# A change to a kernel

A Trainium2 kernel in raw Bass. Each change is traced through the code before it is run; then its result is given, and at the end why.

## The inputs

From the reference program:

~~~python
kernel_name = 'mk_gnn_preln_d2_gnn_r8_8cc54d'
~~~

The reference program's inputs, by name, type and shape:

~~~text
x: float32 [12500, 64]
src: int32 [212500]
dst: int32 [212500]
edge_attr_64: float32 [212500, 64]
L0_gnn_W1: float32 [64, 128]
L0_gnn_b1: float32 [128]
L0_gnn_W2: float32 [128, 64]
L0_gnn_b2: float32 [64]
L0_gnn_bn_gamma: float32 [64]
L0_gnn_bn_beta: float32 [64]
L1_gnn_W1: float32 [64, 64]
L1_gnn_b1: float32 [64]
L1_gnn_W2: float32 [64, 64]
L1_gnn_b2: float32 [64]
L1_gnn_ln_w: float32 [1]
L1_gnn_ln_b: float32 [1]
~~~

## The kernel

This version passes the check below. Parts that the changes do not touch are left out, as marked.

~~~python
from contextlib import ExitStack
import concourse.bass as bass
from concourse import mybir
ALU = mybir.AluOpType
ACT = mybir.ActivationFunctionType
F32 = mybir.dt.float32
I32 = mybir.dt.int32
F16 = mybir.dt.float16
BF16 = mybir.dt.bfloat16
FP8 = mybir.dt.float8e4
X = mybir.AxisListType.X
ds = bass.ds
P = 128
F = 64
FE = F + 1
HID = 128
PN = 125
W = 128
NT = 10
SUB = 5
NSUB = PN // SUB
XC = 3 * F + 2
AP_STEP = 4
NSLOT = 4
# ... lines 25 to 27 left out
NA = 4
NBANK = 4
TURN_GAP = 2.6
DENSE = (50, 67, 67)
# ... lines 32 to 37 left out
NCH = 4
def make_plan(k, D, built, groups, with_gather, at0):
# ... lines 40 to 42 left out
    pe, act, dve, sp, pool = [], [], [], [], []
    seq = []
    if k == 0:
        seq = [("built", w) for w in built]
    else:
        old = [w for w in range(D) if w not in built]
        n_b = 0
        for q in range(D):
            if n_b < len(built) and q >= 3 and (q - 2) * len(built) >= n_b * (D - 4):
                seq.append(("built", built[n_b]))
                n_b += 1
            else:
                seq.append(("loaded", old.pop(0)))
        assert not old and n_b == len(built)
    b = at0["b"]
    for q, (kind, w) in enumerate(seq):
        last = None
        if kind == "built":
# ... lines 61 to 92 left out
    for u, (due, kind, v) in enumerate(use):
        t = max(due, t + TURN_GAP)
        turn[kind, v] = u
        pe.append((t, "turn", u))
        dve.append((t + 2.1, "add", u))
    pe, act, dve, sp = ([(kind, v) for _, kind, v in sorted(e)] for e in (pe, act, dve, sp))
    gats = [n for n, g in enumerate(groups) if g in with_gather]
    return dict(D=D, seq=seq, built=built, groups=groups, gats=gats, gat_of={n: i for i, n in enumerate(gats)},
                use=[(kind, v) for _, kind, v in use], turn=turn, pe=pe, act=act, dve=dve, sp=sp, **at0)
def kernel_body(nc, x, src, dst, edge, W01, b01, W02, b02, gamma, beta,
                          W11, b11, W12, b12, ln_w, ln_b, out):
    N = x.shape[0]
    E = src.shape[0]
    J = N // PN
    G = E // (P * NT)
    R = (E - G * P * NT) // 2
    assert N == J * PN and 1 < R <= P and E == G * P * NT + 2 * R and PN == NSUB * SUB
    NG = G + 1
    JF = J * F
    JC = J // NCH
    assert J % NCH == 0 and J % 2 == 0 and J % AP_STEP == 0 and J // AP_STEP == NSUB
    D0, D1 = DENSE[0], DENSE[1]
    assert D1 == DENSE[2] and RED < D0 < D1
    QG = [(PN * d * (E // N) - MARGIN) // (P * NT) for d in DENSE]
    G0 = QG[0]
    KC = J * SUB
    NB0 = D0 * NSUB
    NBLD = (D0 + D1 - D0 + RED) * NSUB
    NC = (NBLD + P - 1) // P
    NROW = E // P
    NRB = (NROW + P - 1) // P
    SHIFT = RED * NSUB
    assert KC <= 512 and NROW * P <= E and NC * P <= 2048
    pe, act, dve, pool, sp = nc.tensor, nc.scalar, nc.vector, nc.gpsimd, nc.sync
    engines = [pe, act, dve, pool, sp]
    with ExitStack() as ctx:
        def sb(name, shape, dt=F32):
            return ctx.enter_context(nc.sbuf_tensor(name, shape, dt))
        def sem(name):
            return ctx.enter_context(nc.semaphore(name))
        tables = [nc.dram_tensor(f"table{k}", [N, 3 * F], BF16, kind="Internal").ap() for k in range(3)]
        deg_dram = nc.dram_tensor("deg_dram", [1, N], F32, kind="Internal").ap()
# ... lines 135 to 141 stand in the diff
        o_g = o_e + NEDGE * n_e
        o_S = o_g + NSLOT * NT * 3 * F // 2
        o_oh = o_S + NS * NT * W // 2
        n_oh = KC // 2
        o_ob = o_oh + NOH * n_oh
        n_ob = (PN + 1) // 2
        o_v = o_ob + NOH * n_ob
        o_q = o_v + 2 * F
        AR = o_q + 2 * FE
        acc = sb("acc", [P, N + W])
        arena = sb("arena", [P, AR])
        X1 = arena[:, 0:JF]
        C = arena[:, o_A:o_A + JF]
        H = arena[:, o_A + JF:o_A + 2 * JF]
        assert 2 * JF == NA * n_A and JF <= o_A and 2 * J <= AR - o_v
        mean = arena[:, o_v:o_v + J]
        var = arena[:, o_v + J:o_v + 2 * J]
        pst = arena[:, o_e:o_e + (J + 7) // 8 * F].rearrange("p (c f) -> p c f", f=F)
        srcT = sb("srcT", [P, NT, G - G0], I32)
# ... lines 161 to 163 left out
        iota1 = sb("iota1", [P, KC], F16)
        iota0 = sb("iota0", [P, W], F16)
        src_l = sb("src_l", [P, 2], I32)
        dst_l = sb("dst_l", [P, 2], I32)
        dstb_l = sb("dstb_l", [P, 1], I32)
        rel_l = sb("rel_l", [P, 5])
        relh_l = sb("relh_l", [P, 2], F16)
        base = sb("base", [1, NG], I32)
        iota = sb("iota", [P, W])
        rowid = sb("rowid", [P, 1], I32)
# ... lines 174 to 187 left out
        dis = sb("dis", [P, J])
        dis2 = sb("dis2", [P, J])
# ... lines 190 to 193 left out
        cnt = sb("cnt", [P, D1])
        run_i = sb("run_i", [P, NC], I32)
        run_f = sb("run_f", [P, 5, NC])
        first_f = sb("first_f", [P, NRB])
        run_first = sb("run_first", [P, NRB], I32)
        flag = sb("flag", [1, 1], I32)
        bad = sb("bad", [1, 2])
        g_src = sb("g_src", [P, NT], I32)
        g_dst = sb("g_dst", [P, NT], I32)
        g_cur = sb("g_cur", [P, NT])
        psum = ctx.enter_context(nc.psum_tensor("psum", [P, 8, 512], F32))
        ps_b = [psum[:, i, 0:KC] for i in range(NBANK)]
        ps_v = [psum[:, i, 0:3 * F + 1] for i in (4, 7)]
        ps_q = psum[:, 5, 0:3 * FE]
        ps_g = psum[:, 6, 0:W]
# ... lines 209 to 212 left out
        Xs = arena[:, 0:o_A].bitcast(BF16).rearrange("p (j x) -> p j x", x=XC)
        Xp = [Xs[:, :, i * F:(i + 1) * F] for i in range(3)]
        def part(o, k, n):
            return arena[:, o + k * n:o + (k + 1) * n]
        def A(k):
            return part(o_A, k, n_A).bitcast(FP8).rearrange("p (j d) -> p j d", d=P)
        def oh(k):
            return part(o_oh, k, n_oh).bitcast(F16)
        def ob(k):
            return part(o_ob, k, n_ob).bitcast(F16)[:, 0:PN]
        def ebuf(k, i=0):
            return part(o_e + k * n_e, i, NT * FE)
        def e3(k):
            upper = part(o_e, k, n_e).bitcast(BF16)[:, 1:2 * n_e:2]
            return upper.rearrange("p (s t f) -> p t s f", s=3, t=NT)
        def gbuf(n):
            return part(o_g, n, NT * 3 * F // 2).bitcast(BF16).rearrange("p (t f) -> p t f", f=3 * F)
        def sbuf(n):
            return part(o_S, n, NT * W // 2).bitcast(BF16).rearrange("p (t w) -> p t w", w=W)
        def vbuf(k):
            return part(o_v, k, F)
        def qbuf(k):
            return part(o_q, k, FE)
        order0 = []
        for n in range(max(G0, NG - G0)):
            order0 += [g for g in (G0 + n, n) if (g < NG if g >= G0 else n < G0) and (g != n or n < G0)]
        assert sorted(order0) == list(range(NG))
        l_src, l_dst, l_small, l_w, l_first = sem("l_src"), sem("l_dst"), sem("l_small"), sem("l_w"), sem("l_first")
# ... lines 241 to 247 stand in the diff
        v_tile, v_bad, v_flag = (sem(n) for n in ("v_tile", "v_bad", "v_flag"))
        p_turn, v_turn = sem("p_turn"), sem("v_turn")
        v_seq = sem("v_seq")
        v_mean, k_cen, v_cen, a_sq, v_var, a_sd, v_nrm = (
            sem(n) for n in ("v_mean", "k_cen", "v_cen", "a_sq", "v_var", "a_sd", "v_nrm"))
        a_spl, v_spl = sem("a_spl"), sem("v_spl")
        p_loop, a_loop, v_loop = sem("p_loop"), sem("a_loop"), sem("v_loop")
        v_set, a_dsq = sem("v_set"), sem("a_dsq")
        v_oh, p_bld, a_ev, p_app, v_fold = (sem(n) for n in ("v_oh", "p_bld", "a_ev", "p_app", "v_fold"))
        v_S, v_rest1, v_rest2, p_q, v_fq, p_win, v_add = (
            sem(n) for n in ("v_S", "v_rest1", "v_rest2", "p_q", "v_fq", "p_win", "v_add"))
        d_gat = [sem(f"d_gat{i}") for i in range(NSLOT)]
        d_edg = [sem(f"d_edg{i}") for i in range(NEDGE)]
        d_cnt = [sem(f"d_cnt{i}") for i in range(NA)]
        st_cnt = [sem(f"st_cnt{i}") for i in range(NA)]
        v_pass = sem("v_pass")
        p_hid, a_hid, p_up, v_up, p_sum, v_part = (
            sem(n) for n in ("p_hid", "a_hid", "p_up", "v_up", "p_sum", "v_part"))
        v_dis, a_dis, v_bnc, a_bsq, v_bvar, a_bsd, v_x1, v_w12 = (
            sem(n) for n in ("v_dis", "a_dis", "v_bnc", "a_bsq", "v_bvar", "a_bsd", "v_x1", "v_w12"))
        p_node, v_node = sem("p_node"), sem("v_node")
        v_fm, a_fsq, v_fv, a_fsd, v_fb, a_fin, v_out = (
            sem(n) for n in ("v_fm", "a_fsq", "v_fv", "a_fsd", "v_fb", "a_fin", "v_out"))
        t_src, t_dst, t_edg, t_gat, t_gd, t_cur, t_S, t_mm, t_add, t_end, t_go = (
            sem(n) for n in ("t_src", "t_dst", "t_edg", "t_gat", "t_gd", "t_cur", "t_S", "t_mm", "t_add", "t_end",
                             "t_go"))
        tally = {"seq": 0, "sum": 0}
        def V(ins):
            tally["seq"] += 1
            ins.then_inc(v_seq, 1)
            dve.wait_ge(v_seq, tally["seq"])
        edge_g = edge[0:G * P * NT, :].rearrange("(g p t) f -> g p t f", p=P, t=NT)
        edge_r = edge[G * P * NT:E, :].rearrange("(p t) f -> p t f", t=2)
        src_g = src[0:G * P * NT].rearrange("(g p t) -> g p t", p=P, t=NT)
        dst_g = dst[0:G * P * NT].rearrange("(g p t) -> g p t", p=P, t=NT)
        src_r = src[G * P * NT:E].rearrange("(p t) -> p t", t=2)
        dst_r = dst[G * P * NT:E].rearrange("(p t) -> p t", t=2)
        dst_row = dst[0:NROW * P].rearrange("(t e) -> t e", e=P)
        blocks = [(b, min(P, G - b)) for b in range(0, G, P)]
        NB = len(blocks)
        EG = P * NT
        NE = NC * P
        o_run = 2 * NB * EG
        assert o_run + 3 * NE <= N + W and 2 * NE <= o_run
# ... lines 292 to 297 stand in the diff
        o_t = o_w + 2 * NB * EG
        rel_r, src_r1 = (part(o_t, i, NE) for i in range(2))
        iota_s = part(o_t + 2 * NE, 0, NE // 2).bitcast(F16)
        less = [part(o_t, i, NE // 2).bitcast(BF16) for i in range(2)]
        onesb = part(o_t, 2, NE // 2).bitcast(BF16)[:, 0:P]
        iota_si = part(o_t, 0, NE).bitcast(I32)
        assert o_t + 2 * NE + NE // 2 <= o_v
        def by_run(t):
            return t.rearrange("p (c e) -> p c e", e=P)
        def per_run(t):
            return t.rearrange("p (c a) -> p c a", a=1).broadcast_to([P, NC, P])
        N_RAW = NB * 16
        N_SMALL = 5 * 16
        N_W = 12 * 16
        xv = x.rearrange("(j p) f -> p j f", p=PN)
        x1v = x1_dram.rearrange("(p j) f -> p (j f)", p=PN)
        outv = out.rearrange("(j p) f -> p j f", p=PN)
        assert 4 * NB <= 10
        nt_b = min(NT, 512 // G)
        turns = [(t0, min(nt_b, NT - t0)) for t0 in range(0, NT, nt_b)]
# ... lines 318 to 327 stand in the diff
        chunk = [(c * JC, (c + 1) * JC) for c in range(NCH)]
        def sp_load():
            for b in range(NRB):
                r = min(P, NROW - b * P)
                sp.dma_start(run_first[0:r, b:b + 1], dst_row[b * P:b * P + r, 0:1],
                             allow_slow_non_contiguous=True).then_inc(l_first, 16)
            for k, a, s in ((1, src, l_src), (0, dst, l_dst)):
                for b, (g0, r) in enumerate(blocks):
                    sp.dma_start(raw(k, b, r).bitcast(I32),
                                 a[g0 * EG:(g0 + r) * EG].rearrange("(g e) -> g e", e=EG)).then_inc(s, 16)
            sp.dma_start(base[0:1, 0:G], dst[0:G * EG].rearrange("(g e) -> e g", e=EG)[0:1, :],
                         allow_slow_non_contiguous=True).then_inc(l_small, 16)
            last = dst[G * EG:G * EG + 1].rearrange("(a b) -> a b", a=1)
            sp.dma_start(base[0:1, G:NG], last).then_inc(l_small, 16)
            sp.dma_start(src_l[0:R, :], src_r).then_inc(l_small, 16)
            sp.dma_start(dst_l[0:R, :], dst_r).then_inc(l_small, 16)
            sp.dma_start(dstb_l[0:R, :], last.broadcast_to([R, 1])).then_inc(l_small, 16)
            for t, a in ((w01[:, :], W01), (w02[:, :], W02), (w11[0:F, :], W11), (w12[0:F, :], W12),
                         (w11[F:F + 1, :], b11.rearrange("(a b) -> a b", a=1)),
                         (w12b[F:F + 1, :], b12.rearrange("(a b) -> a b", a=1))):
                sp.dma_start(t, a).then_inc(l_w, 16)
            sp.dma_start(b01c[:, :], b01.rearrange("(a b) -> a b", b=1)).then_inc(l_w, 16)
            for i, a in enumerate((b02, gamma, beta)):
                sp.dma_start(rows[:, i, :], a.rearrange("(a b) -> a b", a=1).broadcast_to([P, F])).then_inc(l_w, 16)
            for i, a in enumerate((ln_w, ln_b)):
                sp.dma_start(lnwb[:, i:i + 1],
# ... lines 354 to 360 stand in the diff
            act.wait_ge(l_dst, N_RAW)
            for b, (g0, r) in enumerate(blocks):
                act.copy(relf[b], raw(0, b, r).bitcast(I32)).then_inc(a_raw, 1)
        def act_runs():
            act.wait_ge(d_run, 2 * NC * 16)
# ... lines 366 to 382 stand in the diff
            dve.memset(epst[:, :], EPS)
            V(dve.memset(mm[:, :], 0.0))
            dve.memset(ones[:, :], 1.0)
            dve.memset(onesb[:, :], 1.0)
            V(dve.tensor_scalar(ident[:, :], iota[:, 0:P], rowf[:, 0:1], None, ALU.is_equal))
            dve.tensor_copy(identb[:, :], ident[:, :])
            dve.tensor_scalar(idscale[:, :], ident[:, :], 1.0 / SCALE, None, ALU.mult).then_inc(v_ident, 1)
            dve.wait_ge(v_ident, 1)
            bound, late, limit = run_f[:, 0, :], run_f[:, 3, :], run_f[:, 2, :]
            V(dve.tensor_copy(bound, run_i[:, :]))
            V(dve.tensor_scalar(late, bound, float(NB0), None, ALU.is_ge))
            V(dve.scalar_tensor_tensor(out=bound, in0=late, scalar=-float(SHIFT), in1=bound,
# ... lines 395 to 408 left out
        def pe_first_rows():
            for b in range(NRB):
                pe.wait_ge(v_less, b + 1)
                for q in range(0, NE, 512):
                    m = min(512, NE - q)
# ... lines 414 to 416 left out
        def dve_rows():
            dve.wait_ge(p_less, NRB)
            got = ps_r.rearrange("p b n -> p (b n)")[:, 0:NE]
# ... lines 420 to 449 left out
        def dve_keys():
# ... lines 451 to 453 left out
            it = iota[:, :].rearrange("p (a e) -> p a e", a=1).broadcast_to([P, NC, P])
# ... lines 455 to 482 left out
        def dve_edge_lists():
# ... lines 484 to 497 left out
            V(dve.tensor_scalar(mm[:, 0:1], mm[:, 14:15], float(W - 1), None, ALU.is_gt))
# ... lines 499 to 525 left out
                for b0, m in keyrows:
                    pe.wait_ge(v_turn, n - 1)
                    for b in range(m):
                        t = pe.transpose(ps_t[n % 2][:, b * P:(b + 1) * P], mat[:, (b0 + b) * P:(b0 + b + 1) * P],
                                         ident[:, :])
                    t.then_inc(p_turn, 1)
                    n += 1
        def dve_turn_keys():
            n = 2 * NTU
            for tgt in (keyT, modT):
                for b0, m in keyrows:
                    dve.wait_ge(p_turn, n + 1)
                    dve.tensor_copy(tgt[:, b0 * P:(b0 + m) * P], ps_t[n % 2][:, 0:m * P]).then_inc(v_turn, 1)
# ... lines 539 to 547 stand in the diff
                if c % 2:
                    dve.wait_ge(v_mean, k * NCH + c + 1)
                    dve.tensor_tensor(v3(H, j0, j1), v3(X1, j0, j1), bc_f(mean, j0, j1),
                                      ALU.subtract).then_inc(v_cen, 1)
            for c, (j0, j1) in enumerate(chunk):
                dve.wait_ge(a_sq, k * NCH + c + 1)
                dve.tensor_reduce(var[0:PN, j0:j1], v3(C, j0, j1), X, ALU.add).then_inc(v_var, 1)
            for c, (j0, j1) in enumerate(chunk):
                dve.wait_ge(a_sd, k * NCH + c + 1)
                V(dve.reciprocal(var[0:PN, j0:j1], var[0:PN, j0:j1]))
                if k == 1:
                    V(dve.tensor_tensor(var[0:PN, j0:j1], var[0:PN, j0:j1], dis[0:PN, j0:j1], ALU.mult))
                dve.scalar_tensor_tensor(out=v3(H, j0, j1), in0=v3(H, j0, j1), scalar=0.0, in1=bc_f(var, j0, j1),
                                         op0=ALU.max, op1=ALU.mult).then_inc(v_nrm, 1)
        def pool_norm(k):
            for c, (j0, j1) in enumerate(chunk):
                if c % 2 == 0:
                    pool.wait_ge(v_mean, k * NCH + c + 1)
                    pool.tensor_tensor(v3(H, j0, j1), v3(X1, j0, j1), bc_f(mean, j0, j1),
                                       ALU.subtract).then_inc(k_cen, 1)
        def act_norm(k):
            for c, (j0, j1) in enumerate(chunk):
                if c % 2:
                    act.wait_ge(v_cen, k * (NCH // 2) + c // 2 + 1)
                else:
                    act.wait_ge(k_cen, k * (NCH // 2) + c // 2 + 1)
                act.activation(C[0:PN, j0 * F:j1 * F], H[0:PN, j0 * F:j1 * F], ACT.Square).then_inc(a_sq, 1)
            for c, (j0, j1) in enumerate(chunk):
                act.wait_ge(v_var, k * NCH + c + 1)
                act.activation(var[0:PN, j0:j1], var[0:PN, j0:j1], ACT.Sqrt, bias=epst[0:PN, 0:1],
                               scale=1.0 / F).then_inc(a_sd, 1)
        def act_split(k, i, c):
            j0, j1 = chunk[c]
            if i == 0:
                act.wait_ge(v_nrm, k * NCH + c + 1)
            else:
                act.wait_ge(v_spl, k * 2 * NCH + (i - 1) * NCH + c + 1)
            act.copy(Xp[i][0:PN, j0:j1, :], v3(H if i == 0 else C, j0, j1)).then_inc(a_spl, 1)
        def dve_split(k, i, c):
            j0, j1 = chunk[c]
            dve.wait_ge(a_spl, k * 3 * NCH + i * NCH + c + 1)
            if i < 2:
                dve.tensor_tensor(v3(C, j0, j1), v3(H if i == 0 else C, j0, j1), Xp[i][0:PN, j0:j1, :],
                                  ALU.subtract).then_inc(v_spl, 1)
# ... lines 592 to 601 stand in the diff
        def pe_self_loops(k):
            pe.wait_ge(v_nrm, (k + 1) * NCH)
            for c, j0, j1 in loops:
                if c >= 2 and c % 2:
                    pe.wait_ge(v_loop, (k - 1) * L_DVE + (c - 2) // 2 + 1)
                elif c >= 2:
                    pe.wait_ge(a_loop, (k - 1) * L_ACT + (c - 2) // 2 + 1)
                for j in range(j0, j1):
                    t = pe.transpose(ps_h[c % 2][0:F, (j - j0) * PN:(j - j0 + 1) * PN],
                                     H[0:PN, j * F:(j + 1) * F], ident[0:PN, 0:PN])
                t.then_inc(p_loop, 1)
        def loop_got(c, j0, j1):
            return ps_h[c % 2][0:F, 0:(j1 - j0) * PN].rearrange("f (j p) -> f j p", p=PN)
# ... lines 615 to 624 left out
        def dve_enter(k):
            if k == 0:
                for q in range(NEDGE):
                    V(dve.memset(ebuf(q).rearrange("p (t f) -> p t f", f=FE)[:, :, F:FE], 1.0))
                dve.wait_ge(k_zero, 1)
# ... lines 630 to 632 left out
            if k < 2:
                dve.memset(Xs[0:PN, :, 3 * F:3 * F + 1], 1.0).then_inc(v_set, 1)
        def pe_enter(k):
            pe.wait_ge(a_spl, (k + 1) * 3 * NCH)
# ... lines 637 to 640 left out
        def act_enter(k):
            if k == 1:
                act.activation(acc[F:F + 1, 0:N], acc[F:F + 1, 0:N], ACT.Sqrt,
# ... lines 644 to 646 left out
        def pool_enter(k):
            pool.wait_ge(st_tab, tab_done(k))
        def sp_enter(k):
            sp.wait_ge(a_spl, (k + 1) * 3 * NCH)
            if k > 0:
                sp.wait_ge(p_loop, k * len(loops))
                for i in range(NA):
# ... lines 654 to 656 left out
        for k in range(3):
            built = (range(D0), range(D0 - RED, D1), ())[k]
# ... lines 659 to 666 left out
        got_cnt, kept_before, kept, n_got, n_kept = {}, {}, [], [0] * NA, [0] * NA
        last_b = {}
        for k in range(3):
            pl = plans[k]
            for i, n in enumerate(pl["gats"]):
                slot = (pl["g0"] + i) % NSLOT
                count[slot] += 16 * shape(pl["groups"][n])[1]
                gat_sum[k, n] = count[slot]
            b = pl["b"]
            for q, (kind, w) in enumerate(pl["seq"]):
                slot = (pl["d0"] + q) % NA
                kept_before[k, q] = n_kept[slot]
                if kind == "built":
                    n_kept[slot] += 16
                    b += NSUB
                    last_b[k, q] = b
                else:
                    n_got[slot] += 16
                    got_cnt[k, q] = n_got[slot]
            kept.append(list(n_kept))
        def dve_pass(k):
            pl = plans[k]
            fe = FE if k == 0 else F
            for kind, v in pl["dve"]:
                if kind == "oh":
# ... lines 692 to 694 left out
                    dve.tensor_scalar(oh(v % NOH), iota1[:, :], keyT[:, v:v + 1], None,
                                      ALU.is_equal).then_inc(v_oh, 1)
                elif kind == "S":
# ... lines 698 to 701 left out
                    if g < G:
                        rel = relT[:, :, g:g + 1].broadcast_to([P, NT, W])
                        it = iota0[:, :].rearrange("p (a w) -> p a w", a=1).broadcast_to([P, NT, W])
                        dve.tensor_tensor(S, rel, it, ALU.is_equal).then_inc(v_S, 1)
                    else:
                        rel = relh_l[0:R, :].rearrange("p (t a) -> p t a", a=1).broadcast_to([R, 2, W])
                        it = iota0[0:R, :].rearrange("p (a w) -> p a w", a=1).broadcast_to([R, 2, W])
                        dve.tensor_tensor(S[0:R, 0:2, :], rel, it, ALU.is_equal).then_inc(v_S, 1)
                elif kind in ("rest1", "rest2"):
                    parts, nt = shape(pl["groups"][v])
                    e, i = v % NEDGE, 0 if kind == "rest1" else 1
# ... lines 713 to 720 left out
                elif kind == "fold_q":
# ... lines 722 to 727 left out
                elif kind == "fold_v":
# ... lines 729 to 737 left out
                elif kind == "add":
# ... lines 739 to 743 left out
                    if kind_u == "grp":
                        g = pl["groups"][n]
                        b = dve.value_load(base[0:1, g:g + 1], min_val=0, max_val=N - 1)
                        win, got = acc[0:fe, ds(b, W)], ps_g[0:fe, :]
                    else:
                        w = pl["seq"][n][1]
                        win, got = acc[0:F, w * PN:(w + 1) * PN], ps_g[0:F, 0:PN]
                    dve.tensor_tensor(win, win, got, ALU.add).then_inc(v_add, 1)
            dve.wait_ge(v_add, pl["u0"] + len(pl["use"]))
        def pe_pass(k):
# ... lines 754 to 756 left out
            for kind, v in pl["pe"]:
                if kind == "bld":
# ... lines 759 to 763 left out
                elif kind == "app":
                    q, i = v
                    n = pl["d0"] + q
                    slot = n % NA
                    if i == 0:
                        if pl["seq"][q][0] == "built":
                            pe.wait_ge(a_ev, last_b[k, q])
                        else:
                            pe.wait_ge(d_cnt[slot], got_cnt[k, q])
                        if n >= 2:
                            pe.wait_ge(v_fold, n - 1)
                    for j in range(i * AP_STEP, (i + 1) * AP_STEP):
                        last = pe.matmul(ps_v[n % 2][0:PN, 0:xc], A(slot)[0:PN, j, 0:PN], Xs[0:PN, j, 0:xc],
                                         start=(j == 0), stop=(j == J - 1))
                    if i == NSUB - 1:
                        last.then_inc(p_app, 1)
                elif kind == "grp":
# ... lines 781 to 792 left out
                    if gathered:
                        slot = (pl["g0"] + pl["gat_of"][v]) % NSLOT
                        pe.wait_ge(d_gat[slot], gat_sum[k, v])
                        to = ps_q.rearrange("p (s f) -> p s f", s=3)[:, :, 0:F]
                        for t in range(nt):
                            last = pe.matmul(to, S[0:parts, t, :],
                                             gbuf(slot)[0:parts, t, :].rearrange("p (s f) -> p s f", s=3),
                                             start=(k > 0 and t == 0), stop=(t == nt - 1))
                    last.then_inc(p_q, 1)
                elif kind == "turn":
# ... lines 803 to 815 left out
        def act_pass(k):
            pl = plans[k]
            for kind, (b, q, i) in pl["act"]:
                n = pl["d0"] + q
                slot = n % NA
                if i == 0:
                    if n >= NA:
                        act.wait_ge(p_app, n - NA + 1)
                    if kept_before[k, q]:
                        act.wait_ge(st_cnt[slot], kept_before[k, q])
                act.wait_ge(p_bld, b + 1)
                act.activation(A(slot)[0:PN, :, i * SUB:(i + 1) * SUB],
                               ps_b[b % NBANK][0:PN, :].rearrange("p (j r) -> p j r", r=SUB), ACT.Copy,
                               scale=SCALE, saturate=False).then_inc(a_ev, 1)
        def pool_gather(k, i):
# ... lines 831 to 833 left out
            slot = (pl["g0"] + i) % NSLOT
            for t in range(nt):
                idx = srcT[:, t, g - G0:g - G0 + 1] if g < G else src_l[0:R, t:t + 1]
                pool.indirect_dma_start(
                    out=gbuf(slot)[0:parts, t, :], out_offset=None, in_=tables[k],
                    in_offset=bass.IndirectOffsetOnAxis(ap=idx, axis=0)).then_inc(d_gat[slot], 16)
# ... lines 840 to 843 left out
                    pool.wait_ge(p_q, pl["f0"] + pl["gats"][i - NSLOT] + 1)
                pool_gather(k, i)
        def sp_pass(k):
            pl = plans[k]
            for kind, v in pl["sp"]:
                if kind == "edges":
                    g = pl["groups"][v]
                    parts, nt = shape(g)
                    if v >= NEDGE:
                        sp.wait_ge(p_q, v - NEDGE + 1)
                    to = ebuf(v % NEDGE).rearrange("p (t f) -> p t f", f=FE)
                    sp.dma_start(to[0:parts, 0:nt, 0:F], edge_g[g] if g < G else edge_r).then_inc(d_edg[v % NEDGE], 16)
# ... lines 856 to 862 stand in the diff
                    slot = n % NA
                    if v >= NA:
# ... lines 865 to 871 stand in the diff
            dve.wait_ge(v_fold, plans[k]["d0"] + DENSE[k])
            dve.tensor_reduce(mm[0:PN, 15:16], cnt[0:PN, 0:DENSE[k]], X, ALU.add).then_inc(v_chk, 1)
            dve.wait_ge(p_sum, SUM_CHECK[k])
            V(dve.tensor_scalar(bad[0:1, 1:2], ps_s[0:1, 0:1], SCALE * QG[k] * EG, None, ALU.is_equal))
            V(dve.tensor_scalar(bad[0:1, 1:2], bad[0:1, 1:2], -1.0, 1.0, ALU.mult, ALU.add))
            V(dve.tensor_tensor(bad[0:1, 0:1], bad[0:1, 0:1], bad[0:1, 1:2], ALU.max))
            dve.tensor_copy(flag[:, :], bad[0:1, 0:1]).then_inc(v_flag, 1)
        def pe_check(k):
            pe.wait_ge(v_chk, k + 1)
            pe.matmul(ps_s[0:1, 0:1], mm[0:PN, 15:16], ones[0:PN, 0:1], start=True, stop=True).then_inc(p_sum, 1)
        SUM_CHECK = (2, 5)
        SUM_BN = (3, 4)
        SUM_GN = (6, 7)
        def slow_begin(k):
            if k == 0:
                dve.memset(acc[:, :], 0.0).then_inc(t_cur, 1)
# ... lines 888 to 905 left out
        def slow_group(k, g, parts, nt):
# ... lines 907 to 922 left out
            for t in range(nt):
                pool.indirect_dma_start(
                    out=gb[0:parts, t, :], out_offset=None, in_=tables[k],
# ... lines 926 to 949 left out
            with nc.Fori(0, (N + W - 1) // W, 1, engines=[pe.engine, dve.engine]) as w:
                cur = g_cur[0:parts, 0:nt].rearrange("p (t a) -> p t a", a=1).broadcast_to([parts, nt, W])
                it = iota[0:parts, :].rearrange("p (a w) -> p a w", a=1).broadcast_to([parts, nt, W])
# ... lines 953 to 968 left out
                dve.tensor_scalar(g_cur[0:parts, 0:nt], g_cur[0:parts, 0:nt], float(W), None,
                                  ALU.subtract).then_inc(t_cur, 1)
                win = acc[0:rows_a, ds(w * W, W)]
                dve.tensor_tensor(win, win, ps_g[0:rows_a, 0:W], ALU.add).then_inc(t_add, 1)
# ... lines 973 to 1002 left out
        hbuf = [H[:, i * 500:(i + 1) * 500] for i in range(3)]
        hid = [(j, min(J, j + JH)) for j in range(0, J, JH)]
# ... lines 1005 to 1036 left out
        def dve_perceptron():
            dve.wait_ge(l_w, N_W)
            for c in range(NU):
                a = hid[2 * c][0]
                last = min(2 * c + 1, NH - 1)
                j1 = hid[last][1]
                dve.wait_ge(p_up, last + 1)
                dve.tensor_tensor(v3(C, a, j1), ps_t[c % 2][0:PN, 0:(j1 - a) * F].rearrange("p (j f) -> p j f", f=F),
                                  bc_row(rows[0:PN, 0, :], j1 - a), ALU.add).then_inc(v_up, 1)
                dve.wait_ge(v_up, c + 1)
                V(dve.tensor_reduce(pst[0:PN, c, :], C[0:PN, a * F:j1 * F].rearrange("p (j f) -> p f j", f=F), X,
                                    ALU.add))
        def sp_degrees():
# ... lines 1050 to 1064 stand in the diff
            V(dve.tensor_tensor(dis2[0:PN, :], dis[0:PN, :], dis[0:PN, :], ALU.mult))
        def act_degrees():
            act.wait_ge(v_dis, 1)
            act.activation(dis[0:PN, :], dis[0:PN, :], ACT.Sqrt).then_inc(a_dis, 1)
        def pe_node_sum(n, *terms):
            for i, t in enumerate(terms):
                last = pe.matmul(ps_s[0:PN, 0:n], ones[0:PN, 0:PN], t, start=(i == 0), stop=(i == len(terms) - 1))
            last.then_inc(p_sum, 1)
        def dve_batch_norm():
            dve.tensor_reduce(st[0:PN, 3, :], pst[0:PN, 0:NU, :].rearrange("p c f -> p f c"), X,
                              ALU.add).then_inc(v_part, 1)
            dve.wait_ge(p_sum, SUM_BN[0])
            V(dve.tensor_scalar(st[0:PN, 0, :], ps_s[0:PN, 0:F], 1.0 / N, None, ALU.mult))
            for c, (j0, j1) in enumerate(chunk):
                dve.tensor_tensor(v3(C, j0, j1), v3(C, j0, j1), bc_row(st[0:PN, 0, :], JC),
                                  ALU.subtract).then_inc(v_bnc, 1)
            for c, (j0, j1) in enumerate(chunk):
                dve.wait_ge(a_bsq, c + 1)
                V(dve.tensor_reduce(pst[0:PN, c, :], H[0:PN, j0 * F:j1 * F].rearrange("p (j f) -> p f j", f=F), X,
                                    ALU.add))
            dve.tensor_reduce(st[0:PN, 3, :], pst[0:PN, 0:NCH, :].rearrange("p c f -> p f c"), X,
                              ALU.add).then_inc(v_part, 1)
            dve.wait_ge(p_sum, SUM_BN[1])
            dve.tensor_scalar(st[0:PN, 2, :], ps_s[0:PN, 0:F], 1.0 / N, None, ALU.mult).then_inc(v_bvar, 1)
# ... lines 1089 to 1091 left out
            dve.wait_ge(k_xb, 1)
            for c, (j0, j1) in enumerate(chunk):
                V(dve.tensor_tensor(v3(C, j0, j1), v3(C, j0, j1), bc_row(st[0:PN, 2, :], JC), ALU.mult))
                dve.tensor_tensor(v3(X1, j0, j1), v3(X1, j0, j1), v3(C, j0, j1), ALU.add).then_inc(v_x1, 1)
            dve.wait_ge(v_x1, NCH)
            V(dve.tensor_scalar(w12a[:, :], w12[0:F, :], GW, None, ALU.mult))
            dve.scalar_tensor_tensor(out=w12b[0:F, :], in0=w12[0:F, :], scalar=1.0 - GW, in1=w12a[:, :],
                                     op0=ALU.mult, op1=ALU.add).then_inc(v_w12, 1)
        def pe_batch_norm():
            pe.wait_ge(v_part, 1)
            pe_node_sum(F, st[0:PN, 3, :])
            pe.wait_ge(v_part, 2)
            pe_node_sum(F, st[0:PN, 3, :])
        def act_batch_norm():
            for c, (j0, j1) in enumerate(chunk):
                act.wait_ge(v_bnc, c + 1)
                act.activation(H[0:PN, j0 * F:j1 * F], C[0:PN, j0 * F:j1 * F], ACT.Square).then_inc(a_bsq, 1)
            act.wait_ge(v_bvar, 1)
            act.activation(st[0:PN, 2, :], st[0:PN, 2, :], ACT.Sqrt, bias=epst[0:PN, 0:1]).then_inc(a_bsd, 1)
# ... lines 1111 to 1117 stand in the diff
            pe.wait_ge(v_pass, k + 1)
            pe.wait_ge(a_dsq, 1)
            pe.wait_ge(v_w12, 1)
            for c, (j0, j1) in enumerate(nodes):
                if c >= 2:
                    pe.wait_ge(v_node, (k - 1) * NN + c - 1)
                for j in range(j0, j1):
                    t = pe.matmul(ps_t[c % 2][0:PN, (j - j0) * F:(j - j0 + 1) * F], acc_j[0:F + 1, j, :], wt[:, :],
                                  start=True, stop=True)
                t.then_inc(p_node, 1)
        def node_got(c):
            j0, j1 = nodes[c]
            return ps_t[c % 2][0:PN, 0:(j1 - j0) * F].rearrange("p (j f) -> p j f", f=F)
        done_by = [next(c for c, (j0, j1) in enumerate(nodes) if j1 >= a1) for a0, a1 in chunk]
        def dve_conv1():
            for c, (j0, j1) in enumerate(nodes):
                dve.wait_ge(p_node, c + 1)
                dve.scalar_tensor_tensor(out=v3(H, j0, j1), in0=node_got(c), scalar=0.0, in1=bc_f(dis2, j0, j1),
                                         op0=ALU.max, op1=ALU.mult).then_inc(v_node, 1)
        def act_split2():
            for i in range(3):
                for d, (j0, j1) in enumerate(chunk):
                    if i == 0:
                        act.wait_ge(v_node, done_by[d] + 1)
                    else:
                        act.wait_ge(v_spl, 2 * 2 * NCH + (i - 1) * NCH + d + 1)
                    act.copy(Xp[i][0:PN, j0:j1, :], v3(H if i == 0 else C, j0, j1)).then_inc(a_spl, 1)
        def dve_conv2():
            for c, (j0, j1) in enumerate(nodes):
                dve.wait_ge(p_node, NN + c + 1)
                dve.scalar_tensor_tensor(out=v3(C, j0, j1), in0=node_got(c), scalar=0.0, in1=bc_f(dis, j0, j1),
                                         op0=ALU.max, op1=ALU.mult).then_inc(v_node, 1)
                dve.wait_ge(v_node, NN + c + 1)
                V(dve.tensor_reduce(mm[0:PN, c:c + 1], C[0:PN, j0 * F:j1 * F], X, ALU.add))
        half = JF // 2
        def dve_graph_norm():
            dve.tensor_reduce(sc[0:PN, 0:1], mm[0:PN, 0:NN], X, ALU.add).then_inc(v_part, 1)
            dve.wait_ge(p_sum, SUM_GN[0])
            dve.tensor_scalar(sc[0:PN, 1:2], ps_s[0:PN, 0:1], -1.0 / (N * F), None, ALU.mult).then_inc(v_fm, 1)
            dve.wait_ge(v_fm, 1)
            V(dve.tensor_scalar(H[0:PN, half:JF], C[0:PN, half:JF], sc[0:PN, 1:2], None, ALU.add))
            dve.tensor_tensor_reduce(H[0:PN, half:JF], H[0:PN, half:JF], H[0:PN, half:JF], 1.0, 0.0, ALU.mult,
                                     ALU.add, sc[0:PN, 4:5]).then_inc(v_part, 1)
            dve.wait_ge(p_sum, SUM_GN[1])
            dve.tensor_scalar(sc[0:PN, 3:4], ps_s[0:PN, 0:1], 1.0 / (N * F), None, ALU.mult).then_inc(v_fv, 1)
            dve.wait_ge(a_fsd, 1)
            V(dve.reciprocal(sc[0:PN, 3:4], sc[0:PN, 3:4]))
# ... lines 1165 to 1171 stand in the diff
                                  ALU.add).then_inc(v_out, 1)
        def pe_graph_norm():
            pe.wait_ge(v_part, 3)
            pe_node_sum(1, sc[0:PN, 0:1])
            pe.wait_ge(v_part, 4)
            pe.wait_ge(a_fsq, 1)
            pe_node_sum(1, sc[0:PN, 2:3], sc[0:PN, 4:5])
        def act_graph_norm():
            act.wait_ge(v_fm, 1)
            act.activation(H[0:PN, 0:half], C[0:PN, 0:half], ACT.Square, bias=sc[0:PN, 1:2],
                           accum_out=sc[0:PN, 2:3]).then_inc(a_fsq, 1)
            act.wait_ge(v_fv, 1)
            act.activation(sc[0:PN, 3:4], sc[0:PN, 3:4], ACT.Sqrt, bias=epst[0:PN, 0:1]).then_inc(a_fsd, 1)
            act.wait_ge(v_fb, 1)
            for c, (j0, j1) in enumerate(chunk):
                act.activation(C[0:PN, j0 * F:j1 * F], C[0:PN, j0 * F:j1 * F], ACT.Identity, bias=sc[0:PN, 5:6],
# ... lines 1188 to 1202 stand in the diff
            pe_first_rows()
            pe_turn_src()
            pe_turn_lists()
            pe_turn_keys()
            pe_enter(0)
        def act_first():
            act_load()
            act_norm(0)
            for i in range(3):
                for c in range(NCH):
                    act_split(0, i, c)
            act_runs()
            act_enter(0)
        def dve_first():
# ... lines 1217 to 1224 left out
            for i in range(3):
                for c in range(NCH):
# ... lines 1227 to 1230 left out
        def pool_first():
# ... lines 1232 to 1236 left out
            pool.memset(acc[:, :], 0.0).then_inc(k_zero, 1)
# ... lines 1238 to 1240 left out
        def sp_first():
            sp_load()
            sp_table(0)
            sp.wait_ge(v_turn, N_TURN)
            sp.wait_ge(v_set, 1)
            sp_enter(0)
        def pe_second():
            pe_perceptron()
            pe_batch_norm()
            pe_self_loops(1)
            pe_enter(1)
        def act_second():
            act_perceptron()
# ... lines 1254 to 1260 stand in the diff
            act_self_loops(1)
            act_enter(1)
        def dve_second():
            dve_perceptron()
            dve_degrees()
            dve_batch_norm()
            dve_norm(1)
            for i in range(3):
                for c in range(NCH):
                    dve_split(1, i, c)
            dve_self_loops(1)
            dve_enter(1)
        def pool_second():
# ... lines 1274 to 1285 left out
        def pe_self_loops2():
            pe.wait_ge(v_node, NN)
            for c, j0, j1 in loops:
# ... lines 1289 to 1292 left out
                for j in range(j0, j1):
                    t = pe.transpose(ps_h[c % 2][0:F, (j - j0) * PN:(j - j0 + 1) * PN],
                                     H[0:PN, j * F:(j + 1) * F], ident[0:PN, 0:PN])
# ... lines 1296 to 1300 left out
        def dve_third():
            dve_conv1()
            for i in range(3):
                for c in range(NCH):
# ... lines 1305 to 1336 left out
def kernel(**inputs):
# ... lines 1338 to 1343 left out
    for name in _INS:
        a = _np.ascontiguousarray(inputs[name])
        arrays[f"in_{name}_dram"] = a
        args.append(nc.dram_tensor(f"in_{name}_dram", a.shape, _mybir.dt.from_np(a.dtype), kind="ExternalInput").ap())
    out = nc.dram_tensor("out_0_dram", inputs['x'].shape, _mybir.dt.float32, kind="ExternalOutput").ap()
# ... lines 1349 to 1351 left out
~~~

## The check

Each version is built for the chip and then run in the instruction-level simulator with its race detector on. The run must end, and the outputs must be finite and agree with the reference within bounds. A version can fail by a data race, a semaphore race, a deadlock, NaN or inf, wrong values, a read of memory that it has not written, or a refusal by the build. The simulator fills memory that was never written with NaN and refuses most reads of bytes that still belong to an earlier tile. The race detector takes semaphore waits and drains, with what follows from them, as order. Queue order serves between TensorE's matmuls and transposes, except in the row-tile case below; on another engine it does not order a compute instruction's write after an earlier compute instruction's read, whatever the distance. It also counts as data races, when nothing orders them, two engines on one PSUM bank and 32-partition quadrant, reads included; two matmuls from different row tiles of one tiling mode into one bank and quadrant; and two Pool instructions in which different Q7 cores both read or both write the same 16 partitions, the cores being counted from each operand's start partition. A wait on an engine's compute instruction covers its earlier compute instructions. Most reads of SBUF or PSUM bytes last written under another tensor's name are refused, padding included.

## Change 1, to the kernel above

~~~diff
--- before.py
+++ after.py
@@ -135,7 +135,7 @@
         x1_dram = nc.dram_tensor("x1_dram", [N, F], F32, kind="Internal").ap()
         o_A = J * XC // 2
         n_A = J * P // 4
-        counts = nc.dram_tensor("counts", [D1, PN, n_A], I32, kind="Internal").ap()
+        counts = nc.dram_tensor("counts", [D1, P, n_A], I32, kind="Internal").ap()
         o_w = o_A + NA * n_A
         o_e = o_w
         n_e = 3 * NT * FE
@@ -241,7 +241,7 @@
         l_x = [sem(f"l_x{c}") for c in range(NCH)]
         l_xr = sem("l_xr")
         st_tab, st_deg, st_x1, st_out = sem("st_tab"), sem("st_deg"), sem("st_x1"), sem("st_out")
-        k_iota, k_zero, k_xb = sem("k_iota"), sem("k_zero"), sem("k_xb")
+        k_iota, k_spare, k_zero, k_xb = sem("k_iota"), sem("k_spare"), sem("k_zero"), sem("k_xb")
         a_raw, a_run = sem("a_raw"), sem("a_run")
         v_ident, v_first, v_less, p_less = (sem(n) for n in ("v_ident", "v_first", "v_less", "p_less"))
         v_row, d_row, v_run, d_run, v_key = (sem(n) for n in ("v_row", "d_row", "v_run", "d_run", "v_key"))
@@ -292,6 +292,9 @@
         def raw(k, b, r):
             return acc[0:r, (k * NB + b) * EG:(k * NB + b + 1) * EG]
         rows_i, runs_i, rund_i = (acc[:, o_run + i * NE:o_run + (i + 1) * NE].bitcast(I32) for i in range(3))
+        seed_w = acc[:, o_run + 3 * NE:o_run + 3 * NE + W].bitcast(I32)
+        seed_k = acc[:, o_run + 3 * NE + W:o_run + 3 * NE + W + KC].bitcast(I32)
+        assert o_run + 3 * NE + W + KC <= N + W
         fl, okay = (acc[:, i * NE:(i + 1) * NE] for i in range(2))
         relf = [part(o_w, b, EG)[0:r] for b, (g0, r) in enumerate(blocks)]
         srcf = [part(o_w, NB + b, EG)[0:r] for b, (g0, r) in enumerate(blocks)]
@@ -318,10 +321,15 @@
         keyrows = [(b0, min(4, NC - b0)) for b0 in range(0, NC, 4)]
         NTU = len(turns)
         N_TURN = 2 * NTU + 2 * len(keyrows)
+        def bands():
+            return (0, PN // 16 * 16), (PN // 16 * 16, PN)
+        NBAND = 2
         def bc_f(t, j0, j1):
             return t[0:PN, j0:j1].rearrange("p (j a) -> p j a", a=1).broadcast_to([PN, j1 - j0, F])
         def v3(t, j0, j1):
             return t[0:PN, j0 * F:j1 * F].rearrange("p (j f) -> p j f", f=F)
+        def v3p(t, p0, p1, j0, j1):
+            return t[p0:p1, j0 * F:j1 * F].rearrange("p (j f) -> p j f", f=F)
         def bc_row(t, n):
             return t.rearrange("p (a f) -> p a f", a=1).broadcast_to([PN, n, F])
         acc_j = acc[:, 0:N].rearrange("f (j p) -> f j p", p=PN)
@@ -354,7 +362,8 @@
                              a.rearrange("(a b) -> a b", a=1).broadcast_to([P, 1])).then_inc(l_w, 16)
         def act_load():
             for c, (j0, j1) in enumerate(chunk):
-                act.dma_start(v3(X1, j0, j1), xv[:, j0:j1, :]).then_inc(l_x[c], 16)
+                for p0, p1 in bands():
+                    act.dma_start(v3p(X1, p0, p1, j0, j1), xv[p0:p1, j0:j1, :]).then_inc(l_x[c], 16)
             act.wait_ge(l_src, N_RAW)
             for b, (g0, r) in enumerate(blocks):
                 act.copy(srcf[b], raw(1, b, r).bitcast(I32)).then_inc(a_raw, 1)
@@ -366,17 +375,18 @@
             act.wait_ge(p_less, NRB)
             act.copy(src_r1, runs_i).then_inc(a_run, 1)
         def pool_iotas():
-            pool.iota(H[:, 0:W].bitcast(I32), pattern=[[1, W]], base=0, channel_multiplier=0).then_inc(k_iota, 1)
+            pool.iota(seed_w, pattern=[[1, W]], base=0, channel_multiplier=0).then_inc(k_iota, 1)
             pool.iota(rowid[:, :], pattern=[[0, 1]], base=0, channel_multiplier=1).then_inc(k_iota, 1)
-            pool.iota(C[:, 0:KC].bitcast(I32), pattern=[[1, KC]], base=1, channel_multiplier=0).then_inc(k_iota, 1)
+            pool.iota(seed_k, pattern=[[1, KC]], base=1, channel_multiplier=0).then_inc(k_iota, 1)
             pool.iota(run_i[:, :], pattern=[[P, NC]], base=0, channel_multiplier=1).then_inc(k_iota, 1)
             pool.iota(iota_si[:, 0:NB0], pattern=[[1, NB0]], base=0, channel_multiplier=0).then_inc(k_iota, 1)
             pool.iota(iota_si[:, NB0:NE], pattern=[[1, NE - NB0]], base=NB0 - SHIFT,
                       channel_multiplier=0).then_inc(k_iota, 1)
+            pool.memset(arena[PN // 32 * 32:P, o_A:o_A + NA * n_A], 0.0).then_inc(k_spare, 1)
         def dve_constants():
             dve.wait_ge(k_iota, 6)
-            V(dve.tensor_copy(iota1[:, :], C[:, 0:KC].bitcast(I32)))
-            V(dve.tensor_copy(iota[:, :], H[:, 0:W].bitcast(I32)))
+            V(dve.tensor_copy(iota1[:, :], seed_k))
+            V(dve.tensor_copy(iota[:, :], seed_w))
             V(dve.tensor_copy(iota0[:, :], iota[:, :]))
             V(dve.tensor_copy(rowf[:, :], rowid[:, :]))
             V(dve.tensor_copy(iota_s[:, :], iota_si[:, :]))
@@ -539,9 +549,10 @@
                     n += 1
             dve.wait_ge(v_turn, N_TURN)
         def dve_norm(k):
+            dve.wait_ge(k_spare, 1)
             for c, (j0, j1) in enumerate(chunk):
                 if k == 0:
-                    dve.wait_ge(l_x[c], 16)
+                    dve.wait_ge(l_x[c], NBAND * 16)
                 V(dve.tensor_reduce(mean[0:PN, j0:j1], v3(X1, j0, j1), X, ALU.add))
                 dve.tensor_scalar(mean[0:PN, j0:j1], mean[0:PN, j0:j1], 1.0 / F, None,
                                   ALU.mult).then_inc(v_mean, 1)
@@ -592,10 +603,11 @@
         def sp_table(k):
             for c, (j0, j1) in enumerate(chunk):
                 sp.wait_ge(a_spl, k * 3 * NCH + 2 * NCH + c + 1)
-                sp.dma_start(tables[k].rearrange("(j p) f -> p j f", p=PN)[:, j0:j1, :],
-                             Xs[0:PN, j0:j1, 0:3 * F]).then_inc(st_tab, 16)
+                for p0, p1 in bands():
+                    sp.dma_start(tables[k].rearrange("(j p) f -> p j f", p=PN)[p0:p1, j0:j1, :],
+                                 Xs[p0:p1, j0:j1, 0:3 * F]).then_inc(st_tab, 16)
         def tab_done(k):
-            return (k + 1) * NCH * 16
+            return (k + 1) * NCH * NBAND * 16
         loops = [(c, j0, min(J, j0 + 4)) for c, j0 in enumerate(range(0, J, 4))]
         L_ACT = (len(loops) + 1) // 2
         L_DVE = len(loops) // 2
@@ -856,7 +868,7 @@
                 elif kind == "keep":
                     slot = (pl["d0"] + v) % NA
                     sp.wait_ge(a_ev, last_b[k, v])
-                    sp.dma_start(counts[pl["seq"][v][1]], part(o_A, slot, n_A)[0:PN, :].bitcast(I32)).then_inc(
+                    sp.dma_start(counts[pl["seq"][v][1]], part(o_A, slot, n_A).bitcast(I32)).then_inc(
                         st_cnt[slot], 16)
                 elif kind == "fetch":
                     n = pl["d0"] + v
@@ -865,7 +877,7 @@
                         sp.wait_ge(p_app, n - NA + 1)
                     if kept_before[k, v]:
                         sp.wait_ge(st_cnt[slot], kept_before[k, v])
-                    sp.dma_start(part(o_A, slot, n_A)[0:PN, :].bitcast(I32), counts[pl["seq"][v][1]]).then_inc(
+                    sp.dma_start(part(o_A, slot, n_A).bitcast(I32), counts[pl["seq"][v][1]]).then_inc(
                         d_cnt[slot], 16)
         v_chk = sem("v_chk")
         def dve_check(k):
@@ -1050,15 +1062,17 @@
             sp.wait_ge(v_pass, 1)
             sp.dma_start(deg_dram, acc[F:F + 1, 0:N]).then_inc(st_deg, 16)
             sp.wait_ge(st_deg, 16)
-            sp.dma_start(v3(X1, 0, J), xv).then_inc(l_xr, 16)
-            sp.dma_start(dis[0:PN, :], deg_dram.rearrange("a (j p) -> (a p) j", p=PN),
-                         allow_slow_non_contiguous=True).then_inc(st_deg, 16)
+            for p0, p1 in bands():
+                sp.dma_start(v3p(X1, p0, p1, 0, J), xv[p0:p1]).then_inc(l_xr, 16)
+            for p0, p1 in bands():
+                sp.dma_start(dis[p0:p1, :], deg_dram.rearrange("a (j p) -> (a p) j", p=PN)[p0:p1, :],
+                             allow_slow_non_contiguous=True).then_inc(st_deg, 16)
         def pool_residual():
-            pool.wait_ge(l_xr, 16)
+            pool.wait_ge(l_xr, NBAND * 16)
             pool.wait_ge(l_w, N_W)
             pool.tensor_tensor(v3(X1, 0, J), v3(X1, 0, J), bc_row(rows[0:PN, 2, :], J), ALU.add).then_inc(k_xb, 1)
         def dve_degrees():
-            dve.wait_ge(st_deg, 32)
+            dve.wait_ge(st_deg, 16 + NBAND * 16)
             dve.tensor_scalar(dis[0:PN, :], dis[0:PN, :], 1.0, None, ALU.add).then_inc(v_dis, 1)
             dve.wait_ge(a_dis, 1)
             V(dve.reciprocal(dis[0:PN, :], dis[0:PN, :]))
@@ -1111,7 +1125,8 @@
         def sp_x1():
             for c, (j0, j1) in enumerate(chunk):
                 sp.wait_ge(v_x1, c + 1)
-                sp.dma_start(x1v[:, j0 * F:j1 * F], X1[0:PN, j0 * F:j1 * F]).then_inc(st_x1, 16)
+                for p0, p1 in bands():
+                    sp.dma_start(x1v[p0:p1, j0 * F:j1 * F], X1[p0:p1, j0 * F:j1 * F]).then_inc(st_x1, 16)
         nodes = [(j, min(J, j + 8)) for j in range(0, J, 8)]
         NN = len(nodes)
         def pe_by_node(k, wt):
@@ -1165,7 +1180,7 @@
             V(dve.tensor_tensor(sc[0:PN, 3:4], sc[0:PN, 3:4], lnwb[0:PN, 0:1], ALU.mult))
             dve.scalar_tensor_tensor(out=sc[0:PN, 5:6], in0=sc[0:PN, 1:2], scalar=sc[0:PN, 3:4],
                                      in1=lnwb[0:PN, 1:2], op0=ALU.mult, op1=ALU.add).then_inc(v_fb, 1)
-            dve.wait_ge(l_xr, 32)
+            dve.wait_ge(l_xr, 2 * NBAND * 16)
             for c, (j0, j1) in enumerate(chunk):
                 dve.wait_ge(a_fin, c + 1)
                 dve.tensor_tensor(X1[0:PN, j0 * F:j1 * F], X1[0:PN, j0 * F:j1 * F], C[0:PN, j0 * F:j1 * F],
@@ -1188,15 +1203,17 @@
                                scale=sc[0:PN, 3:4]).then_inc(a_fin, 1)
         def sp_reload_x1():
             sp.wait_ge(v_pass, 3)
-            sp.dma_start(X1[0:PN, :], x1v).then_inc(l_xr, 16)
+            for p0, p1 in bands():
+                sp.dma_start(X1[p0:p1, :], x1v[p0:p1, :]).then_inc(l_xr, 16)
         def sp_store():
             for c, (j0, j1) in enumerate(chunk):
                 sp.wait_ge(v_out, c + 1)
-                sp.dma_start(outv[:, j0:j1, :], v3(X1, j0, j1)).then_inc(st_out, 16)
-            sp.wait_ge(st_out, NCH * 16)
+                for p0, p1 in bands():
+                    sp.dma_start(outv[p0:p1, j0:j1, :], v3p(X1, p0, p1, j0, j1)).then_inc(st_out, 16)
+            sp.wait_ge(st_out, NCH * NBAND * 16)
             sp.wait_ge(st_tab, tab_done(2))
-            sp.wait_ge(st_x1, NCH * 16)
-            sp.wait_ge(st_deg, 32)
+            sp.wait_ge(st_x1, NCH * NBAND * 16)
+            sp.wait_ge(st_deg, 16 + NBAND * 16)
             for i in range(NA):
                 sp.wait_ge(st_cnt[i], kept[2][i])
         def pe_first():
@@ -1254,7 +1271,7 @@
             act_degrees()
             act_batch_norm()
             act_norm(1)
-            act.wait_ge(st_x1, NCH * 16)
+            act.wait_ge(st_x1, NCH * NBAND * 16)
             for i in range(3):
                 for c in range(NCH):
                     act_split(1, i, c)
~~~

### Trace

1. Hunks in order.
- `counts` grows from PN to P rows.
- New semaphore `k_spare`.
- `seed_w`, `seed_k`: I32 views of `acc` behind `rund_i`, with an assert.
- `bands()` = (0,112), (112,125); `NBAND` = 2; `v3p`.
- `act_load`: two DMAs per chunk on `l_x[c]`.
- Iotas move from H and C to the seeds; new Pool memset of `arena[96:128, o_A:o_A+NA*n_A]`, incrementing `k_spare`.
- `dve_constants` reads the seeds.
- `dve_norm`: waits on `k_spare`; `l_x` wait becomes 32.
- `sp_table`, `tab_done` doubled.
- "keep" and "fetch" move 128 partitions of an A slot.
- `sp_degrees`, `pool_residual`, `dve_degrees`: `l_xr` 32, `st_deg` 48.
- `sp_x1`, `l_xr` 64, reload, store, final waits, `st_x1` wait on ACT.

2. Sizes. `J // AP_STEP == NSUB` gives J = 100, N = 12500, JC = 25, JF = 6400, KC = 500. XC = 194, o_A = 9700, n_A = 3200, so the memset covers columns 9700..22499, exactly C and H (2·JF = 12800), ending at o_w. NBLD = (67+RED)·25 and NC·P ≤ 2048; with RED ≥ 0, NC is 14 to 16, NE 1792 to 2048. EG = 1280. The old assert `2 * NE <= o_run` needs o_run ≥ 3584, so NB ≥ 2; `4 * NB <= 10` gives NB = 2, o_run = 5120. New assert: at most 5120 + 6144 + 128 + 500 = 11892 ≤ 12628. It holds. No SBUF tensor grows.

3. Do the seeds overlap other `acc` views? `raw` occupies 0..5119, `fl`/`okay` 0..2·NE, the run views end at o_run+3·NE, and the seeds start there. They are disjoint. The seeds are written under `acc` by Pool and read under `acc` after `dve.wait_ge(k_iota, 6)`; the count of six iotas is unchanged, since the memset increments `k_spare` only.

4. Can `pool.memset(acc[:, :], 0.0)` overwrite the seeds before DVE copies them? The lines before it in `pool_first` (1232 to 1236) are left out. The memset also wipes `fl`, `okay`, `rows_i` and `rund_i`, which DVE uses after `dve_constants`, so any wait that protects those DVE reads also covers the two earlier `V(...)` copies. The wait itself is not printed, so the step rests on that reasoning about the printed buffers. The memset follows the iotas on Pool over the same partitions from partition 0, so the same cores write the same 16 partitions.

5. The new memset against its Pool neighbours. It starts at partition 96 (125 // 32 · 32), a quadrant start, in SBUF, float32. Counted from the start partition, core 0 writes partitions 96..111 and core 1 writes 112..127. The preceding iotas write `iota_si` at o_t ≥ o_w = 22500, `acc`, `rowid`, `run_i`: no byte in 9700..22499. The iotas into H and C were moved out, which removes the two unordered Pool writes of the same bytes.

6. The check counts two Pool instructions in which different cores both write the same 16 partitions as a race. `pool_norm` writes `v3(H, j0, j1)` from partition 0, so partitions 96..124 fall to cores 6 and 7, on bytes the memset wrote. The Trainium skill, GPSIMD Engine Reference, states that consecutive Pool instructions form no barrier between cores. Is there a semaphore path? Memset → `k_spare` → `dve.wait_ge(k_spare, 1)` at the head of `dve_norm` → `v_mean` → `pool.wait_ge(v_mean, k * NCH + c + 1)`. The path exists for c = 0 and c = 2. For iotas and memset on different bytes of partitions 96..127, the rule as worded leaves room: `iota_si` is in the same tensor `arena`, written by cores 6 and 7 with no wait before the memset. The bytes are disjoint, so no memory is shared; this remains the one open reading.

7. Other writers of C and H in partitions 96..124. DVE's subtract into H follows the `k_spare` wait. ACT's Square into C waits on `v_cen` or `k_cen`, both downstream of it. The splits follow `v_nrm`. `act_pass` writes A(slot) after `a_spl`-dependent entry. Could the `k_spare` wait deadlock? The memset sits in `pool_iotas` with no wait ahead of it in that function, and `dve_constants` already needs those iotas. For k = 1 the value 1 is still met, from a single increment.

8. "keep" now reads partitions 125..127 of the slot. Who wrote them? The memset, under `arena`, with zeros. The read is ordered by `sp.wait_ge(a_ev, last_b[k, v])`; ACT's earlier instructions followed `k_cen`, hence `k_spare`. "fetch" writes those partitions from `counts` rows 125..127, all written by the matching keep, and waits on `st_cnt[slot]` as before. The matmul reads `A(slot)[0:PN, ...]` only. `hbuf` views H on 128 partitions and the perceptron may leave float data in 125..127, which the matmul on `A(slot)` does not use. The perceptron lies between passes, and the waits that order partitions 0..124 concern the same instructions, which now span 128. Increments stay one DMA of 16 per keep and fetch, matching `n_kept` and `n_got`.

9. Semaphore counts. `l_x[c]`: two DMAs, 32, waited at 32. `st_tab`: 4·2·16 = 128 per k; `tab_done` gives 128, 256, 384. `st_x1`: 128, waited at 128 by ACT and SP. `st_out`: 128. `st_deg`: 16 from the store, waited at 16 by SP before the two loads are issued, then 48, waited at 48 twice. `l_xr`: 32 after `sp_degrees`, waited at 32 by Pool; 64 after the reload. Could the reload's increments fill the wait at 32? The reload waits on `v_pass` ≥ 3, far behind `k_xb`, which follows Pool's wait. The Trainium skill, DMA: Bandwidth & Descriptors, warns that partial counts on a shared semaphore mean nothing; every printed wait here is the full total of the DMAs issued by then. For `st_tab`, table k+1 stores wait on later `a_spl` values that follow pass k, as before.

10. Do left-out lines still wait on an old count? `pool_second` (1274 to 1285) and lines 1305 to 1336 are not printed; a wait there on `st_x1`, `l_xr` or `st_deg` with an old constant cannot be seen. The printed table waits go through `tab_done`.

11. Band shapes. `xv[0:112, j0:j1, :]` against `v3p` is [112, 25, 64]; the second band is [13, 25, 64] starting at partition 112. These are DMA operands only, with partitions in dim 0. 112 divides by 16, so 16 engines; 13 gives 13 engines. The `dis` load is [112,100] and [13,100] single-element descriptors, 700 and 100 per engine, far below 65,535. The bands are disjoint and cover 0..124, so values are unchanged.

12. Weighing. No printed line gives a certain fault. The riskiest new access is the Pool memset from partition 96 over C and H, against `pool_norm`'s write by other cores; `dve.wait_ge(k_spare, 1)` ahead of `v_mean` closes it. Next come the `acc` memset over the seeds and the cross-core reading of step 6, either of which would show as a data race. The forecast is a pass.

Verdict before the run: it passes the check (chance of passing: 77 in 100).

### Result

The version failed with a data race.

~~~text
RaceCondition: Serialization hazard (Pool instruction with Q7 core 6 writing SBUF partitions 96-111 then Pool instruction with Q7 core 0 writing SBUF partitions 96-111): the earlier instruction is Pool instruction #11 and engine Pool is only synchronized with Pool instructions through #4 when the current instruction issues; two Q7 cores both reading, or both writing, the same 16 SBUF partitions at the same time can corrupt data and hang the Pool engine (seen on trn2 hardware). Make the Pool engine wait for the earlier instruction's completion before it issues the current one.
Earlier instruction:
I-537 :  PL Iota out=[dt.int32@arena_set+28870:[[33030, 128], [1, 542]]] pattern=[[1, 542]] base=1200 channel_multiplier=0  update:S[k_iota]++1
Current instruction:
I-538 :  PL Memset out=[dt.float32@arena_set+3180580:[[33030, 32], [1, 12800]]] mode=Const constant=0  update:S[k_spare]++1
~~~

## Trying a fix

Step 6 left this open: I-537 is the second `iota_si` iota (offset 28870, core 6 on 96-111), I-538 the new memset (3180580 = 96 · 33030 + 9700, core 0), with Pool synchronized through #4. Starting the memset at partition 0 aligns its cores with Pool neighbours on both sides; a wait serves one.

~~~diff
--- before.py
+++ after.py
@@ -383,5 +383,5 @@
             pool.iota(iota_si[:, NB0:NE], pattern=[[1, NE - NB0]], base=NB0 - SHIFT,
                       channel_multiplier=0).then_inc(k_iota, 1)
-            pool.memset(arena[PN // 32 * 32:P, o_A:o_A + NA * n_A], 0.0).then_inc(k_spare, 1)
+            pool.memset(arena[:, o_A:o_A + NA * n_A], 0.0).then_inc(k_spare, 1)
         def dve_constants():
             dve.wait_ge(k_iota, 6)
~~~

Every printed Pool compute instruction now starts at partition 0, so each core keeps its own 16 partitions. The columns still end at `o_w`, and no semaphore count changes. The new risk is partitions 0 to 95 of C and H: printed users follow `k_spare` through `dve_norm`, but a left-out early user could race. A fault hidden in the widened keep and fetch, or in a left-out wait count, is the larger doubt. Chance of passing: 80 in 100.

The patched version passed the check.

The run confirms that starting the memset at partition 0 removes the reported pair: each core then keeps its own partitions, with no wait added, so the fault itself is cured. The patched version was not run on a chip. The memset now also zeroes partitions 0 to 95 of C and H, so it gives up the change's limit to partitions 96 to 127. The pass also bears out the left-out users of those bytes, for this check.

## Why change 1 failed

The deciding rule comes from the check's description and the message: it counts the 16 partitions that two cores share, not the bytes, and it counts cores from each operand's start partition. Before the change, the printed Pool compute operands all started at partition 0, so each partition kept one core without a wait. The Trainium skill, GPSIMD Engine Reference, states that consecutive Pool instructions form no barrier between cores. The message adds that such an overlap can corrupt data and hang the Pool engine, seen on trn2 hardware.

The trace in hindsight. Step 6 found the pair and released it: "The bytes are disjoint, so no memory is shared; this remains the one open reading." It assumed that the Pool rule needs shared bytes. The rule as printed speaks of cores that "both write the same 16 partitions". Step 5 had already placed core 0 on 96..111, and no wait stands between the last iota and the memset, so the race was certain.

Step 5 looked for an unordered Pool write "of the same bytes", but bytes do not decide this rule. Step 6 was also wrong that "the rule as worded leaves room"; its remark that `iota_si` is in "the same tensor `arena`" is true but beside the point, since the rule names no tensor. Step 12 was false in saying "No printed line gives a certain fault", and it ranked the `pool_norm` pair first, though the path through `k_spare` and `v_mean` closes it.

The trace's other worry, the `acc` memset over the seeds, is unchanged in the patched version, which passed.

To carry over. When a Pool compute instruction is added or its operand is moved, count cores from each operand's start partition and compare with the Pool instructions before and after it. Different cores that both read or both write the same 16 partitions need a completion wait, direct or through other engines, or an explicit drain of Pool between the two instructions, or operands whose start partitions give those partitions to the same core, even when the bytes are disjoint.
